# A change to a kernel

A Trainium2 kernel in raw Bass. Each change is traced through the code before it is run; then its result is given, and at the end why.

## The inputs

The reference program's inputs, by name, type and shape:

~~~text
L0_attn_x: float32 [8, 512, 256]
L0_attn_Wq: float32 [256, 256]
L0_attn_bq: float32 [256]
L0_attn_Wk: float32 [256, 256]
L0_attn_bk: float32 [256]
L0_attn_Wv: float32 [256, 256]
L0_attn_bv: float32 [256]
L0_attn_Wo: float32 [256, 256]
L0_attn_bo: float32 [256]
L0_ffn_expert_embeddings: float32 [8, 256]
L0_ffn_first_linear: float32 [8, 512, 256]
L0_ffn_second_linear: float32 [8, 256, 512]
L0_c: float32 [8, 256]
L0_wmod: float32 [256, 1536]
~~~

## The kernel

This version passes the check below. Parts that the changes do not touch are left out, as marked.

~~~python
from collections import namedtuple
from contextlib import ExitStack
import concourse.bass as bass
from concourse import mybir
F32 = mybir.dt.float32
F32R = mybir.dt.float32r
BF16 = mybir.dt.bfloat16
I32 = mybir.dt.int32
U32 = mybir.dt.uint32
ALU = mybir.AluOpType
ACT = mybir.ActivationFunctionType
AX = mybir.AxisListType
P = 128
BATCH, SEQ, D = 8, 512, 256
HEADS, HD = 16, 16
KH = D // P
# ... lines 17 to 19 left out
GROUPS = P // ROWS32
# ... lines 21 to 30 left out
MODS = 6
SA, CA, GA, SB, CB, GB = range(MODS)
Batch = namedtuple("Batch", "n h p")
def batch(h, p):
    return Batch(2 * h + p, h, p)
def full(ap):
    return ap.bitcast(F32)
def wait(eng, sem, value):
    if isinstance(value, int) and value <= 0:
        return
    eng.wait_ge(sem, value)
def steps(eng, step):
    last = BATCH // 2
# ... lines 44 to 53 left out
def adaln_kernel(nc, x, wqT, wkT, wvT, woT, biases, bo, embT, w1T, w2T, cT, wmod, out):
# ... lines 55 to 63 left out
    with ctx:
        def sb(name, shape, dt=F32):
# ... lines 66 to 73 stand in the diff
        neg_b = sb("neg_b", [P, 2, KH])
        bo_row = sb("bo_row", [1, D])
        ident = sb("ident", [P, P])
        same_head = sb("same_head", [P, P])
        head_sum = sb("head_sum", [P, KH, HEADS])
# ... lines 79 to 82 left out
        ones = sb("ones", [P, SEQ])
# ... lines 84 to 92 left out
        c_sb = sb("c_sb", [P, KH, BATCH])
        c_exp = sb("c_exp", [P, KH, BATCH])
        silu = sb("silu", [P, KH, BATCH])
        mod_T = sb("mod_T", [P, 4, KH, BATCH])
        bo_all = sb("bo_all", [P, D])
# ... lines 98 to 101 left out
        mv1 = sb("mv1", [P, TILES, 2])
# ... lines 103 to 150 left out
        def first(name, shape, dt=F32):
            return first_ctx.enter_context(nc.sbuf_tensor(name, shape, dt))
        q_bd = [first(f"q_bd{p}", [P, KH, 2, SEQ]) for p in range(2)]
        kT = [first(f"kT{p}", [P, KH, SEQ]) for p in range(2)]
        h1T = first("h1T", [P, KH, SEQ])
        q_exp = first("q_exp", [P, KH, SEQ])
        k_exp = first("k_exp", [P, KH, SEQ])
        kcum = first("kcum", [P, KH, SEQ])
        rden = [first(f"rden{p}", [P, KH, SEQ]) for p in range(2)]
        sT = [first(f"sT{r}", [P, HEADS, P]) for r in range(2)]
        v_pad = [first(f"v_pad{p}", [P, TILES, HEADS // 2, 4, HD]) for p in range(2)]
# ... lines 162 to 168 stand in the diff
        def pair(name, shape, dt=F32):
            return [sb(f"{name}{q}", shape, dt) for q in range(2)]
# ... lines 171 to 173 left out
        xg = pair("xg", [P, SLOT_TILES, ROW])
        aside = pair("aside", [P, SLOT_TILES, EXPERTS + D])
# ... lines 176 to 182 stand in the diff
        mod_abs = flat[1][:, 0:2 * D].rearrange("b (m d) -> b m d", m=2)
        mod_sign = flat[1][:, 2 * D:4 * D].rearrange("b (m d) -> b m d", m=2)
        bv_wide = sT[1][:, HEADS - KH:HEADS, :]
        two = [ctx.enter_context(nc.psum_tensor(f"bank{i}", [P, 512], F32)) for i in range(2)]
        quad = ctx.enter_context(nc.psum_tensor("quad", [P, GROUPS, 512], F32))
        last2 = [ctx.enter_context(nc.psum_tensor(f"bank{i}", [P, 512], F32)) for i in (6, 7)]
        bank = two + [quad[:, r, :] for r in range(GROUPS)] + last2
        ring = bank[0:2]
# ... lines 191 to 204 stand in the diff
            gap_on e2_on small oh_on carry_on sum_on slot_on slots_on lists_on row_on
            tok_on list_ld back_ld gT_mm x_hi_on x_lo_on m1_mm in_hi_on in_lo_on aside_on w_hi_on w_lo_on w_ld m2_mm y_on scat
        """.split()
        S = {n: sem(n) for n in names}
# ... lines 209 to 231 left out
        def loads_of(e, q):
            return 16 * (e // 2 + 1) if isinstance(e, int) else (e + 2 - q) * 8
        def tok(t):
            return slice(t * P, (t + 1) * P)
        def wide(ap, shape):
# ... lines 237 to 254 stand in the diff
            def load_ga(b):
                wait(sp, S["wog_on"], KH * (b.n - 1))
                sp.dma_start(ga_all[b.p][:, :], mod_dram[b.n, GA * D:(GA + 1) * D].partition_broadcast(P))\
                    .then_inc(ga_in[b.p], 16)
            def load_mod(b):
                wait(sp, rows_out, 32 * (b.n - 1))
                sp.dma_start(mod_all[b.p][:, :, :].rearrange("p m d -> p (m d)"),
                             mod_dram[b.n, SB * D:MODS * D].partition_broadcast(P))\
                    .then_inc(mod_in[b.p], 16)
            def spread_den(b):
                sp.wait_ge(S["den_on"], b.n + 1)
                sp.dma_start(den_dram[b.n], den_sb[:, :]).then_inc(den_out, 16)
                sp.wait_ge(den_out, 16 * (b.n + 1))
                wait(sp, S["rden_on"], b.n)
                sp.dma_start(den_flat[:, :], den_dram[b.n].rearrange("h (g t) -> (h g) t", g=P // HEADS))\
                    .then_inc(den_in, 16)
            def spread_rden(b):
                sp.wait_ge(S["rden_on"], b.n + 1)
                sp.dma_start(rden_dram[b.n].rearrange("h (g t) -> (h g) t", g=P // HEADS), rden_flat[:, :])\
                    .then_inc(rden_out, 16)
                sp.wait_ge(rden_out, 16 * (b.n + 1))
# ... lines 276 to 279 left out
            def load_expert(e, q):
                wait(sp, S["w_lo_on"], 2 * (e - 1) - 1)
                wait(sp, S["gT_mm"], KH * (e - 1))
                sp.dma_start(w1_sb[q][:, :, :], w1T[e].rearrange("(k p) i -> p k i", p=P))\
                    .then_inc(w1_in[q], 16)
                wait(sp, S["w_lo_on"], 2 * (e - 1))
                sp.dma_start(w2_sb[q][:, :, :], w2T[e].rearrange("(k p) d -> p k d", p=P))\
                    .then_inc(w2_in[q], 16)
# ... lines 288 to 297 stand in the diff
                if front:
                    if isinstance(front.n, int) and front.n == 0:
                        wait(sp, S["gate_on"], 4)
                        sp.dma_start(mod_dram, mod_sb[:, :, :].rearrange("b m d -> b (m d)"))\
                            .then_inc(S["mod_out"], 16)
                        wait(sp, S["mod_out"], 16)
# ... lines 304 to 306 left out
                if not attend and route:
                    wait(sp, S["sc_on"], TILES * 2 * BATCH)
# ... lines 309 to 312 left out
                if route:
                    sp.wait_ge(S["row_on"], 2 * (route.n + 1))
                    sp.dma_start(row_tiles[route.n, :, :, 0:ROW_G], h2[:, :, :]).then_inc(rows_out, 16)
# ... lines 316 to 322 left out
            wait(sp, S["scat"], 16 * LISTS)
            for p in range(2):
                wait(sp, x1_out[p], 16 * BATCH // 2)
        @block.gpsimd
        def _(gp):
            gp.memset(ident[:, :], 0.0).then_inc(S["ident_on"], 1)
            gp.memset(causal[:, :, :], 1.0).then_inc(S["mask_on"], 1)
            gp.memset(same_head[:, :], 1.0).then_inc(S["mask_on"], 1)
            gp.memset(ones[:, :], 1.0).then_inc(S["const_on"], 1)
            gp.memset(neg_half[:, :], -0.5).then_inc(S["const_on"], 1)
# ... lines 333 to 357 left out
            def norm1(b):
                hold(gp, S["mean1"], TILES * (b.n + 1))
                hold(gp, S["xn_on"], TILES * b.n)
                base = 4 * b.n
                gp.tensor_scalar(var1[:, :], mv1[:, :, 1], EPS, None, ALU.add).then_inc(S["rstd1_on"], 1)
                gp.tensor_scalar(negm1[:, :], mv1[:, :, 0], -1.0, None, ALU.mult).then_inc(S["rstd1_on"], 1)
                gp.wait_ge(S["rstd1_on"], base + 2)
                gp.tensor_tensor(rstd1[:, :], var1[:, :], neg_half[:, :], ALU.pow).then_inc(S["rstd1_on"], 1)
                gp.wait_ge(S["rstd1_on"], base + 3)
                gp.tensor_tensor(shift1[:, :], negm1[:, :], rstd1[:, :], ALU.mult).then_inc(S["rstd1_on"], 1)
# ... lines 368 to 389 left out
            def norm2(b):
                hold(gp, S["mean2"], TILES * (b.n + 1))
                hold(gp, S["xhat_on"], TILES * b.n)
                gp.tensor_scalar(var2[:, :], mv2[:, :, 1], EPS, None, ALU.add).then_inc(S["rstd2_on"], 1)
                gp.tensor_scalar(negm2[:, :], mv2[:, :, 0], -1.0, None, ALU.mult).then_inc(S["rstd2_on"], 1)
# ... lines 395 to 397 left out
                gp.tensor_tensor(shift2[:, :], negm2[:, :], rstd2[:, :], ALU.mult).then_inc(S["rstd2_on"], 1)
            def row_h(b):
# ... lines 400 to 407 left out
                gp.tensor_tensor(h2[:, :, 0:D], h2[:, :, 0:D],
                                 mod_all[b.p][:, 0, :].unsqueeze(1).to_broadcast(shape), ALU.add)\
                    .then_inc(S["row_on"], 1)
            def step(early, front, attend, route):
                if attend:
                    x_and_bias(attend)
                if route:
# ... lines 415 to 425 stand in the diff
                wait(gp, S["gT_mm"], KH * (e - 1))
                wait(gp, S["aside_on"], e - 1)
                gp.tensor_copy(list_in[q][:, :], tok_i[:, 0, bass.ds(SLOT_TILES * e, SLOT_TILES)])\
# ... lines 429 to 449 left out
            wait(gp, rows_out, 32 * BATCH)
            for p in range(2):
                wait(gp, x1_out[p], 16 * BATCH // 2)
# ... lines 453 to 461 left out
                scatter(e, e % 2)
        @block.scalar
# ... lines 464 to 473 stand in the diff
                for t in range(TILES):
                    act.activation(xn[:, t, :], x_sb[b.p][:, t, :], ACT.Identity,
                                   bias=shift1[:, t:t + 1], scale=rstd1[:, t:t + 1]).then_inc(S["xn_on"], 1)
# ... lines 477 to 486 stand in the diff
            def exp_min(w, out, k, source, done, count):
                act.activation(out[:, k, :], source[:, :], ACT.Relu, bias=neg_b[:, w, k:k + 1],
                               scale=-1.0).then_inc(S[done], 1)
                act.wait_ge(S[done], count + 1)
                act.activation(out[:, k, :], out[:, k, :], ACT.Exp, scale=-1.0).then_inc(S[done], 1)
# ... lines 492 to 502 stand in the diff
                for s in range(2):
                    act.activation(q_bd[b.p][:, :, s, :], qT[b.p][:, :, :], ACT.Copy,
                                   scale=of_head[:, s:s + 1]).then_inc(S["q_bd_on"], 1)
            def front_v(b):
                for r in range(2):
                    act.wait_ge(S["v_mm"], 2 * b.n + r + 1)
                    for t in range(2):
                        act.activation(v_pad[b.p][:, 2 * r + t, :, 0:4:3, :],
                                       V_BANK[r][:, t * D:(t + 1) * D]
                                       .rearrange("p (a b c) -> p a b c", b=2, c=HD), ACT.Copy)\
                            .then_inc(S["v_on"], 1)
            def front_kt(b, r):
                act.wait_ge(S["kt_mm"], 2 * b.n + r + 1)
                n = 2 if r == 0 else TILES - 3
                act.activation(k_tok[b.p][:, 2 * r:2 * r + n, :],
                               KT_BANK[r][:, 0:n * D].rearrange("p (t d) -> p t d", d=D), ACT.Copy)\
                    .then_inc(S["k_tok_on"], 1)
# ... lines 520 to 526 stand in the diff
                wait(act, S["h2_on"], b.n)
                for t in range(TILES):
                    act.activation(xhat[:, t, :], x1[b.p][:, t, :], ACT.Identity,
                                   bias=shift2[:, t:t + 1], scale=rstd2[:, t:t + 1]).then_inc(S["xhat_on"], 1)
            def route_h(b):
                if isinstance(b.n, int) and b.n == 0:
                    wait(act, S["modT_on"], 2)
                for j, k in enumerate(RH_ORDER):
                    act.wait_ge(S["rh_mm"], KH * b.n + j + 1)
                    act.activation(h2T[:, k, :], RH_BANK[k][:, :], ACT.Identity,
                                   bias=mod_T[:, 2, k, bass.ds(b.n, 1)],
                                   scale=mod_T[:, 3, k, bass.ds(b.n, 1)]).then_inc(S["h2T_on"], 1)
            def route_e(b):
                act.wait_ge(S["gap_on"], b.n + 1)
                act.activation(e2[:, :], gap[:, :], ACT.Exp).then_inc(S["e2_on"], 1)
# ... lines 542 to 548 stand in the diff
                        wait(act, S["of_on"], 2)
                    front_h(front)
# ... lines 551 to 553 left out
                if route:
                    normalise_x1(route)
# ... lines 556 to 570 stand in the diff
                for k in range(KH):
                    act.wait_ge(S["gT_mm"], KH * e + k + 1)
                    act.activation(x_hi[q][:, k, :], bank[k][:, :], ACT.Copy)\
                        .then_inc(S["x_hi_on"], 1)
                wait(act, S["y_on"], SLOT_TILES * (e - 1))
                act.activation(aside[q][:, :, :], xg[q][:, :, ROW_W:ROW], ACT.Copy).then_inc(S["aside_on"], 1)
            def weights_hi(e, q):
                wait(act, S["m2_mm"], SLOT_TILES * (e - 1))
                wait(act, w1_in[q], loads_of(e, q))
                act.activation(w1_hi[q][:, :, :], w1_sb[q][:, :, :], ACT.Copy).then_inc(S["w_hi_on"], 1)
                wait(act, w2_in[q], loads_of(e, q))
                act.activation(w2_hi[q][:, :, :], w2_sb[q][:, :, :], ACT.Copy).then_inc(S["w_hi_on"], 1)
# ... lines 583 to 601 left out
        def _(pe):
            mm = nc.tensor.matmul
            pe.wait_ge(S["silu_on"], 3)
# ... lines 605 to 637 stand in the diff
                    wait(pe, S["k_tok_on"], 2 * b.n)
                elif not isinstance(b.n, int) or b.n >= 3:
                    wait(pe, S["lists_on"], b.n - 2)
                for t in range(TILES):
# ... lines 642 to 689 stand in the diff
                for t in range(2 if r == 0 else TILES - 3):
                    for k in range(KH):
                        last = nc.tensor.transpose(KT_BANK[r][:, t * D + k * P:t * D + (k + 1) * P],
                                                   kT[b.p][:, k, tok(2 * r + t)], ident[:, :])
                last.then_inc(S["kt_mm"], 1)
            def front_den(b):
# ... lines 696 to 708 stand in the diff
                            wait(pe, S["masked"], 2 * (TILES * b.n + t) - 1 + r // 2)
                        at = slice(ROWS32 * r, ROWS32 * (r + 1))
                        last = mm(quad[:, r, k * 2 * P:(k + 1) * 2 * P].rearrange("p (s i) -> p s i", s=2),
                                  kT[b.p][at, k, tok(t)], q_bd[b.p][at, k, :, tok(t)], start=True, stop=True)
                        if k == KH - 1 and r % 2 == 1:
                            last.then_inc(S["sc_on"], 1)
            def numerator(b, t):
                pe.wait_ge(S["masked"], 2 * (TILES * b.n + t + 1))
                wait(pe, S["x1_on"], TILES * b.n + t)
                if t == 0:
                    pe.wait_ge(S["v_on"], 4 * (b.n + 1))
                else:
                    wait(pe, S["state_on"], (TILES - 1) * b.n + t)
                    for k in range(KH):
                        mm(o_bank[:, k * P:(k + 1) * P], state[(t - 1) % 2][:, k, :],
                           qT[b.p][:, k, tok(t)], start=True, stop=False, skip_group_check=True)
# ... lines 725 to 728 left out
            def heads_of(b, t, k):
                for h in range(HPH):
# ... lines 731 to 733 left out
                    last = mm(o_bank[at:at + 32, k * P:(k + 1) * P], pair[:, 32 * (h % 2):32 * (h % 2) + 32],
                              sT[t % 2][:, 4 * (h // 2) + 2 * k + h % 2, :], start=(t == 0 and h % 2 == 0), stop=(h % 2 == 1),
                              skip_group_check=True)
                if k == KH - 1:
                    last.then_inc(S["oT_mm"], 1)
            def update_state(b, t):
                if t == 0:
                    pe.wait_ge(S["k_tok_on"], 2 * (b.n + 1))
                    pe.wait_ge(S["v_on"], 4 * (b.n + 1))
                wait(pe, S["state_on"], (TILES - 1) * b.n + t)
                for k in range(KH):
                    last = mm(kv_bank[:, k * P:(k + 1) * P].rearrange("p (a b c) -> p a b c", b=2, c=HD),
# ... lines 746 to 756 left out
            def route_h(b, k, front):
                if k == 1:
                    pe.wait_ge(S["xhat_on"], TILES * (b.n + 1))
                    if front:
                        pe.wait_ge(S["k_on"], KH * front.n + 1)
                    else:
                        wait(pe, S["lists_on"], b.n)
                elif front:
                    pe.wait_ge(S["q_on"], KH * (front.n + 1))
                else:
                    wait(pe, S["k_tok_on"], 2 * BATCH)
# ... lines 768 to 779 left out
            def route_counts(b, front):
                pe.wait_ge(S["oh_on"], b.n + 1)
                wait(pe, S["carry_on"], b.n)
                if front:
                    pe.wait_ge(S["k_tok_on"], 2 * front.n + 1)
# ... lines 785 to 794 left out
            def route_lists(b):
                pe.wait_ge(S["slots_on"], b.n + 1)
                for c in range(2 * TILES):
                    last = mm(LIST_BANK[:, 0:3 * LISTS], in_slot[:, c, :],
                              in_list[:, c, :, :].rearrange("p a l -> p (a l)"), start=(c == 0),
# ... lines 800 to 816 stand in the diff
                    scores(attend, 1)
                if front:
                    front_q(front, 0)
                if attend:
                    update_state(attend, 1)
                    numerator(attend, 0)
                    scores(attend, 2)
# ... lines 824 to 905 left out
        def _(dve):
            v = nc.vector
            v.memset(v_pad[0][:, :, :, :, :], 0.0).then_inc(S["zero_v"], 1)
            dve.wait_ge(S["c_neg"], 1)
            v.tensor_scalar(c_exp[:, :, :], c_exp[:, :, :], 1.0, None, ALU.add).then_inc(S["silu_on"], 1)
            dve.wait_ge(S["silu_on"], 1)
            v.reciprocal(c_exp[:, :, :], c_exp[:, :, :]).then_inc(S["silu_on"], 1)
            dve.wait_ge(S["silu_on"], 2)
            v.tensor_tensor(silu[:, :, :], c_sb[:, :, :], c_exp[:, :, :], ALU.mult).then_inc(S["silu_on"], 1)
            v.memset(v_pad[1][:, :, :, :, :], 0.0).then_inc(S["zero_v"], 1)
# ... lines 916 to 918 left out
            v.memset(head_sum[:, :, :], 0.0).then_inc(S["head_on"], 1)
            dve.wait_ge(S["mask_on"], 5)
            dve.wait_ge(S["const_on"], 8)
            v.tensor_copy(causal_bf[:, :], causal[:, 0, :])
            v.tensor_reduce(odd_head[:, :], same_head[:, :].rearrange("p (g s d) -> p g s d", s=2, d=HD)[:, :, 1, 0],
                            AX.X, ALU.add).then_inc(S["of_on"], 1)
            dve.wait_ge(S["of_on"], 1)
            v.tensor_copy(of_head[:, 1:2], odd_head[:, :])
            v.tensor_scalar(of_head[:, 0:1], odd_head[:, :], -1.0, 1.0, ALU.mult, ALU.add)\
                .then_inc(S["of_on"], 1)
            dve.wait_ge(S["head_on"], 1)
# ... lines 930 to 964 stand in the diff
                v.tensor_scalar(mod_sign[:, :, :], gates, 0.0, 2.0, ALU.is_ge, ALU.mult)\
                    .then_inc(S["gate_on"], 1)
                dve.wait_ge(S["gate_on"], 3)
                v.tensor_scalar(mod_abs[:, :, :], mod_abs[:, :, :], 0.25, None, ALU.max)\
                    .then_inc(S["bias_on"], 1)
# ... lines 970 to 987 stand in the diff
                    v.bn_stats(stat1[:, t, :], x_sb[b.p][:, t, :]).then_inc(S["stats1"], 1)
                hold(dve, S["stats1"], TILES * (b.n + 1))
                for t in range(TILES):
                    v.bn_aggr(mv1[:, t, :], stat1[:, t, :]).then_inc(S["mean1"], 1)
# ... lines 992 to 1002 stand in the diff
                dve.wait_ge(S["k_on"], KH * b.n + k + 1)
                wait(dve, S["den_mm"], b.n)
                v.tensor_tensor_scan(kcum[:, k, :], ones[:, :], kT[b.p][:, k, :], 0.0,
                                     ALU.mult, ALU.add).then_inc(S["kcum_on"], 1)
# ... lines 1007 to 1010 left out
            def normalise(b, t):
# ... lines 1012 to 1015 left out
                v.tensor_tensor(oT[t % 2][:, :, :], o_bank[:, 0:KH * P].rearrange("p (k i) -> p k i", k=KH),
                                rden[b.p][:, :, tok(t)], ALU.mult).then_inc(S["oT_on"], 1)
            def mask(b, t):
                if t == 0 and isinstance(b.n, int) and b.n == 0:
                    wait(dve, S["mod_out"], 16)
                wait(dve, S["oT_mm"], TILES * b.n + t - 1)
                for a in range(2):
                    dve.wait_ge(S["sc_on"], 2 * (TILES * b.n + t) + a + 1)
                    v.tensor_tensor(sT[t % 2][:, 8 * a:8 * (a + 1), :].rearrange("p (r s) i -> p r (s i)", s=2),
                                    quad[:, 2 * a:2 * a + 2, :].rearrange("p r (k c) -> p (r k) c", k=KH),
                                    causal[:, :, :].rearrange("p s i -> p (s i)").unsqueeze(1)
                                    .to_broadcast([P, 4, 2 * P]), ALU.mult).then_inc(S["masked"], 1)
# ... lines 1028 to 1046 left out
            def chain(b):
                done = [0]
# ... lines 1049 to 1092 left out
            def keep_carry(b):
# ... lines 1094 to 1098 left out
                v.tensor_tensor(carry[:, :], carry[:, :], tiles_sum[:, :], ALU.add).then_inc(S["carry_on"], 1)
            def route_slots(b, mark):
# ... lines 1101 to 1104 left out
                v.scalar_tensor_tensor(out=slot[:, :, :], in0=count, scalar=float(CAP), in1=slot[:, :, :],
                                       op0=ALU.is_le, op1=ALU.mult).then_inc(S["slot_on"], 1)
# ... lines 1107 to 1112 left out
            def route_places(b, mark):
# ... lines 1114 to 1128 left out
                for c in range(2 * TILES):
                    ins = v.tensor_scalar(in_slot[:, c, :], iota_128[:, :],
                                          part_f[:, 0, c // 2, c % 2:c % 2 + 1], None, ALU.is_equal)
                ins.then_inc(S["slots_on"], 1)
            def route_lists(b):
# ... lines 1134 to 1151 stand in the diff
                    q_max(front, 1)
                if attend:
                    mask(attend, 1)
                if front:
                    k_max(front, 0)
                    q_max(front, 0)
# ... lines 1158 to 1178 left out
                if route:
                    done, mark = chain(route)
# ... lines 1181 to 1283 left out
~~~

## The check

Each version is built for the chip and then run in the instruction-level simulator with its race detector on. The run must end, and the outputs must be finite and agree with the reference within bounds. A version can fail by a data race, a semaphore race, a deadlock, NaN or inf, wrong values, a read of memory that it has not written, or a refusal by the build. The simulator fills memory that was never written with NaN and refuses most reads of bytes that still belong to an earlier tile. The race detector takes semaphore waits and drains, with what follows from them, as order. Queue order serves between TensorE's matmuls and transposes, except in the row-tile case below; on another engine it does not order a compute instruction's write after an earlier compute instruction's read, whatever the distance. It also counts as data races, when nothing orders them, two engines on one PSUM bank and 32-partition quadrant, reads included; two matmuls from different row tiles of one tiling mode into one bank and quadrant; and two Pool instructions in which different Q7 cores both read or both write the same 16 partitions, the cores being counted from each operand's start partition. A wait on an engine's compute instruction covers its earlier compute instructions. Most reads of SBUF or PSUM bytes last written under another tensor's name are refused, padding included.

## Change 1, to the kernel above

~~~diff
--- before.py
+++ after.py
@@ -66,8 +66,7 @@
             return ctx.enter_context(nc.sbuf_tensor(name, shape, dt))
         def sem(name):
             return ctx.enter_context(nc.semaphore(name))
-        wo_sb = sb("wo_sb", [P, KH, D])
-        wqkv_hi, wqkv_lo = (sb(f"wqkv_{part}", [P, 3, KH, D], F32R) for part in ("hi", "lo"))
+        wq_sb, wk_sb, wv_sb, wo_sb = (sb(f"w{c}_sb", [P, KH, D]) for c in "qkvo")
         emb_sb = sb("emb_sb", [P, KH, EXPERTS])
         bias_in = sb("bias_in", [P, 3, KH])
         bias_p1 = sb("bias_p1", [P, 2, KH])
@@ -162,7 +161,6 @@
         qT = [first(f"qT{p}", [P, KH, SEQ]) for p in range(2)]
         k_tok = [first(f"k_tok{p}", [P, TILES - 1, D]) for p in range(2)]
         den_sb = first("den_sb", [HEADS, SEQ])
-        h1_hi, h1_lo = (first(f"h1_{part}", [P, KH, SEQ], F32R) for part in ("hi", "lo"))
         xhat = first("xhat", [P, TILES, D])
         qk = kcum
         first_ctx.close()
@@ -176,7 +174,6 @@
         x_hi, x_lo = pair("x_hi", [P, KH, CAP], F32R), pair("x_lo", [P, KH, CAP], F32R)
         in_hi, in_lo = pair("in_hi", [P, IB, CAP], F32R), pair("in_lo", [P, IB, CAP], F32R)
         y_sb = x1
-        wqkv_sb = [rden[j // 2][:, j % 2, :].rearrange("p (k d) -> p k d", k=KH) for j in range(3)]
         wmod_sb = [qT[0], qT[1], kT[0]]
         flat = [sT[r][0:BATCH, :, :].rearrange("b h i -> b (h i)") for r in range(2)]
         mod_sb = flat[0][:, 0:MODS * D].rearrange("b (m d) -> b m d", m=MODS)
@@ -191,14 +188,22 @@
         kv_bank = last2[0]
         o_bank = last2[1]
         Q_ORDER, RH_ORDER = (1, 0), (1, 0)
-        Q_BANK, K_BANK, RH_BANK = (ring[0], ring[0]), (ring[1], ring[1]), (ring[0], ring[1])
-        V_BANK, KT_BANK = (ring[1], ring[0]), (ring[1], ring[0])
-        DEN_BANK, LOGIT_BANK, COUNT_BANK, LIST_BANK = ring[0], ring[0], ring[1], ring[1]
+        RH_BANK, V_BANK, KT_BANK = (ring[0], ring[1]), (ring[1], ring[0]), (ring[1], ring[0])
+        LOGIT_BANK, COUNT_BANK, LIST_BANK = ring[0], ring[1], ring[1]
+        MOD_BANK = (bank[4], bank[6], bank[7])
+        def is_first(b):
+            return isinstance(b.n, int) and b.n == 0
+        def q_bank(b, k):
+            return bank[2 + k] if is_first(b) else ring[0]
+        def k_bank(b, k):
+            return bank[4 + k] if is_first(b) else ring[1]
+        def den_bank(b):
+            return bank[2] if is_first(b) else ring[0]
         names = """
-            w_in c_in mod_out ident_on mask_on const_on of_on zero_v c_neg silu_on mod_mm
+            w_in wo_in c_in mod_out ident_on mask_on const_on of_on zero_v c_neg silu_on mod_mm
             mod_ev gate_on mod_t modT_on bias_on bvw_on bo_mm bo_on
             stats1 mean1 rstd1_on xn_on h_mm q_mm k_mm v_mm kt_mm den_mm
-            h1T_on h1_hi_on h1_lo_on qkv_hi_on qkv_lo_on q_expd q_on k_expd k_on v_on k_tok_on
+            h1T_on q_expd q_on k_expd k_on v_on k_tok_on
             kcum_on qk_on den_on rden_on head_on
             q_bd_on sc_on masked oT_mm oT_on kv_mm state_on wo_mm wog_on bog_on xb_on x1_on
             stats2 mean2 rstd2_on xhat_on h2_on rh_mm lg_mm count_mm list_mm h2T_on logits_on top_on topi_on
@@ -237,18 +242,20 @@
             return ap.to_broadcast(shape)
         @block.sync
         def _(sp):
-            sp.dma_start(c_sb[:, :, :], cT.rearrange("(k p) b -> p k b", p=P)).then_inc(S["c_in"], 16)
-            for j in range(3):
+            def load_wmod(j):
                 sp.dma_start(wmod_sb[j][:, :, :],
                              wmod[:, j * 2 * D:(j + 1) * 2 * D].rearrange("(k p) m -> p k m", p=P))\
                     .then_inc(wmod_in[j], 16)
+            sp.dma_start(c_sb[:, :, :], cT.rearrange("(k p) b -> p k b", p=P)).then_inc(S["c_in"], 16)
+            load_wmod(0)
             def load_weights():
-                loads = [(wqkv_sb[0], wqT), (wqkv_sb[1], wkT), (wqkv_sb[2], wvT), (wo_sb[:, :, :], woT),
-                         (emb_sb[:, :, :], embT)]
-                for to, of in loads:
-                    sp.dma_start(to, of.rearrange("(k p) m -> p k m", p=P)).then_inc(S["w_in"], 16)
                 sp.dma_start(bias_in[:, :, :], biases).then_inc(S["w_in"], 16)
-                sp.dma_start(bo_row[:, :], bo.rearrange("(a d) -> a d", a=1)).then_inc(S["w_in"], 16)
+                for to, of in ((wq_sb, wqT), (wk_sb, wkT), (wv_sb, wvT)):
+                    sp.dma_start(to[:, :, :], of.rearrange("(k p) m -> p k m", p=P)).then_inc(S["w_in"], 16)
+            def load_later_weights():
+                for to, of in ((wo_sb, woT), (emb_sb, embT)):
+                    sp.dma_start(to[:, :, :], of.rearrange("(k p) m -> p k m", p=P)).then_inc(S["wo_in"], 16)
+                sp.dma_start(bo_row[:, :], bo.rearrange("(a d) -> a d", a=1)).then_inc(S["wo_in"], 16)
             def load_x(b):
                 wait(sp, S["xb_on"], b.n - 1)
                 sp.dma_start(x_sb[b.p][:, :, :], x_tiles[b.n]).then_inc(x_in[b.p], 16)
@@ -288,10 +295,15 @@
             def step(early, front, attend, route):
                 if attend:
                     spread_rden(attend)
-                if early:
+                if early and isinstance(early.n, int) and early.n == 0:
                     load_x(early)
-                    if isinstance(early.n, int) and early.n == 0:
-                        load_weights()
+                    load_weights()
+                    load_x(batch(0, 1))
+                    load_wmod(1)
+                    load_wmod(2)
+                    load_later_weights()
+                elif early and not (isinstance(early.n, int) and early.n == 1):
+                    load_x(early)
                 if route:
                     sp.wait_ge(S["x1_on"], TILES * (route.n + 1))
                     sp.dma_start(out_tiles[route.n], x1[route.p][:, :, :]).then_inc(x1_out[route.p], 16)
@@ -415,11 +427,13 @@
                     norm2(route)
                 if attend:
                     gate_weights(attend)
+                if early and not attend:
+                    norm1(early)
                 if front:
                     q_times_kcum(front)
                 if route:
                     row_h(route)
-                if early:
+                if early and attend:
                     norm1(early)
             steps(gp, step)
             def gather(e, q):
@@ -464,10 +478,6 @@
         def _(act):
             act.wait_ge(S["c_in"], 16)
             act.activation(c_exp[:, :, :], c_sb[:, :, :], ACT.Exp, scale=-1.0).then_inc(S["c_neg"], 1)
-            def split_weights():
-                wait(act, S["w_in"], 16 * 7)
-                for j in range(3):
-                    act.activation(wqkv_hi[:, j, :, :], wqkv_sb[j], ACT.Copy).then_inc(S["qkv_hi_on"], 1)
             def normalise_x(b):
                 act.wait_ge(S["rstd1_on"], 4 * (b.n + 1))
                 wait(act, S["h_mm"], KH * b.n)
@@ -477,10 +487,6 @@
             def front_h(b):
                 for k in range(KH):
                     act.wait_ge(S["h_mm"], KH * b.n + k + 1)
-                    act.activation(h1_hi[:, k, :], ring[k][:, :], ACT.Identity,
-                                   bias=mod_T[:, 0, k, bass.ds(b.n, 1)],
-                                   scale=mod_T[:, 1, k, bass.ds(b.n, 1)]).then_inc(S["h1_hi_on"], 1)
-                for k in range(KH):
                     act.activation(h1T[:, k, :], ring[k][:, :], ACT.Identity,
                                    bias=mod_T[:, 0, k, bass.ds(b.n, 1)],
                                    scale=mod_T[:, 1, k, bass.ds(b.n, 1)]).then_inc(S["h1T_on"], 1)
@@ -492,11 +498,11 @@
             def exp_q(b, k):
                 done = KH * b.n + Q_ORDER.index(k)
                 act.wait_ge(S["q_mm"], done + 1)
-                exp_min(0, q_exp, k, Q_BANK[k], "q_expd", 2 * done)
+                exp_min(0, q_exp, k, q_bank(b, k), "q_expd", 2 * done)
             def exp_k(b, k):
                 done = KH * b.n + k
                 act.wait_ge(S["k_mm"], done + 1)
-                exp_min(1, k_exp, k, K_BANK[k], "k_expd", 2 * done)
+                exp_min(1, k_exp, k, k_bank(b, k), "k_expd", 2 * done)
             def spread_q(b):
                 act.wait_ge(S["q_on"], KH * (b.n + 1))
                 wait(act, S["sc_on"], TILES * 2 * (b.n - 1))
@@ -520,7 +526,7 @@
             def front_den(b):
                 act.wait_ge(S["den_mm"], b.n + 1)
                 wait(act, den_out, 16 * b.n)
-                act.activation(den_sb[:, :], DEN_BANK[0:HEADS, :], ACT.Copy).then_inc(S["den_on"], 1)
+                act.activation(den_sb[:, :], den_bank(b)[0:HEADS, :], ACT.Copy).then_inc(S["den_on"], 1)
             def normalise_x1(b):
                 act.wait_ge(S["rstd2_on"], 4 * (b.n + 1))
                 wait(act, S["rh_mm"], KH * b.n)
@@ -542,7 +548,6 @@
             def step(early, front, attend, route):
                 if front:
                     if isinstance(front.n, int) and front.n == 0:
-                        split_weights()
                         wait(act, S["modT_on"], 1)
                         wait(act, S["bias_on"], 2)
                         wait(act, S["zero_v"], 2)
@@ -556,15 +561,21 @@
                     route_h(route)
                 if front:
                     exp_k(front, 1)
+                    if is_first(front):
+                        normalise_x(early)
                     front_v(front)
                 if route:
                     route_e(route)
                 if front:
                     front_kt(front, 0)
-                    front_den(front)
-                    front_kt(front, 1)
+                    if is_first(front):
+                        front_kt(front, 1)
+                        front_den(front)
+                    else:
+                        front_den(front)
+                        front_kt(front, 1)
                     spread_q(front)
-                if early:
+                if early and not (front and is_first(front)):
                     normalise_x(early)
             steps(act, step)
             def turn_rows(e, q):
@@ -605,33 +616,47 @@
             def modulate(j):
                 pe.wait_ge(wmod_in[j], 16)
                 for k in range(KH):
-                    last = mm(bank[4 + j][0:BATCH, :], silu[:, k, :], wmod_sb[j][:, k, :],
+                    last = mm(MOD_BANK[j][0:BATCH, :], silu[:, k, :], wmod_sb[j][:, k, :],
                               start=(k == 0), stop=(k == KH - 1))
                 last.then_inc(S["mod_mm"], 1)
+            def turn_modulation(to, first):
+                for j in range(2):
+                    for k in range(KH):
+                        last = nc.tensor.transpose(to[:, (j * KH + k) * BATCH:(j * KH + k + 1) * BATCH],
+                                                   mod_sb[:, first + j, k * P:(k + 1) * P],
+                                                   ident[0:BATCH, 0:BATCH])
+                last.then_inc(S["mod_t"], 1)
+            def project_biases():
+                pe.wait_ge(S["bvw_on"], KH)
+                pe.wait_ge(S["wo_in"], 16 * 3)
+                for k in range(KH):
+                    mm(bank[7][:, 0:D], bv_wide[:, k, :], wo_sb[:, k, :], start=(k == 0), stop=False)
+                mm(bank[7][:, 0:D], ones[0:1, 0:P], bo_row[:, :], start=False, stop=True).then_inc(S["bo_mm"], 1)
             modulate(0)
-            modulate(1)
             pe.wait_ge(S["ident_on"], 2)
             pe.wait_ge(S["mod_ev"], 2)
-            for j in range(2):
-                for k in range(KH):
-                    last = nc.tensor.transpose(bank[3][:, (j * KH + k) * BATCH:(j * KH + k + 1) * BATCH],
-                                               mod_sb[:, j, k * P:(k + 1) * P], ident[0:BATCH, 0:BATCH])
-            last.then_inc(S["mod_t"], 1)
-            modulate(2)
-            pe.wait_ge(S["gate_on"], 1)
-            for j in range(2):
-                for k in range(KH):
-                    last = nc.tensor.transpose(bank[7][:, (j * KH + k) * BATCH:(j * KH + k + 1) * BATCH],
-                                               mod_sb[:, SB + j, k * P:(k + 1) * P], ident[0:BATCH, 0:BATCH])
-            last.then_inc(S["mod_t"], 1)
-            pe.wait_ge(S["bvw_on"], KH)
-            pe.wait_ge(S["w_in"], 16 * 7)
+            turn_modulation(bank[3], SA)
+            pe.wait_ge(S["w_in"], 16 * 4)
             pe.wait_ge(S["const_on"], 2)
-            for k in range(KH):
-                mm(bank[2][:, 0:D], bv_wide[:, k, :], wo_sb[:, k, :], start=(k == 0), stop=False)
-            mm(bank[2][:, 0:D], ones[0:1, 0:P], bo_row[:, :], start=False, stop=True).then_inc(S["bo_mm"], 1)
             pe.wait_ge(S["mask_on"], 5)
             pe.wait_ge(S["head_on"], 3)
+            def first_step(b):
+                front_h(b, 0)
+                front_h(b, 1)
+                pe.wait_ge(S["h1T_on"], KH)
+                for m in (1, 0):
+                    project(q_bank(b, m), wq_sb, m).then_inc(S["q_mm"], 1)
+                    project(k_bank(b, 1 - m), wk_sb, 1 - m).then_inc(S["k_mm"], 1)
+                modulate(1)
+                front_v(b, 0, None)
+                modulate(2)
+                front_v(b, 1, None)
+                front_kt(b, 0)
+                front_kt(b, 1)
+                pe.wait_ge(S["gate_on"], 1)
+                turn_modulation(bank[6], SB)
+                front_den(b)
+                project_biases()
             def front_h(b, k):
                 if k == 0:
                     pe.wait_ge(S["xn_on"], TILES * (b.n + 1))
@@ -642,48 +667,42 @@
                     last = nc.tensor.transpose(ring[k][:, tok(t)], xn[:, t, k * P:(k + 1) * P],
                                                ident[:, :])
                 last.then_inc(S["h_mm"], 1)
-            def project(to, b, j, m):
-                def part(w, h, first=False, last=False):
-                    for k in range(KH):
-                        ins = mm(to[:, :], w[:, j, k, m * P:(m + 1) * P], h[:, k, :],
-                                 start=(first and k == 0), stop=(last and k == KH - 1))
-                    return ins
-                part(wqkv_hi, h1_hi, first=True)
-                part(wqkv_lo, h1_hi)
-                pe.wait_ge(S["h1_lo_on"], KH * (b.n + 1))
-                return part(wqkv_hi, h1_lo, last=True)
+            def project(to, w, m):
+                for k in range(KH):
+                    last = mm(to[:, :], w[:, k, m * P:(m + 1) * P], h1T[:, k, :],
+                              start=(k == 0), stop=(k == KH - 1))
+                return last
             def front_q(b, m):
                 if m == 1:
-                    if isinstance(b.n, int) and b.n == 0:
-                        wait(pe, S["qkv_lo_on"], 3)
-                    pe.wait_ge(S["h1_hi_on"], KH * (b.n + 1))
-                    pe.wait_ge(S["h1T_on"], KH * b.n + 1)
+                    pe.wait_ge(S["h1T_on"], KH * (b.n + 1))
                 else:
                     pe.wait_ge(S["q_on"], KH * b.n + 1)
-                project(Q_BANK[m], b, 0, m).then_inc(S["q_mm"], 1)
+                project(q_bank(b, m), wq_sb, m).then_inc(S["q_mm"], 1)
             def front_k(b, m, route):
                 if m == 1:
                     pe.wait_ge(S["k_on"], KH * b.n + 1)
                     if route:
                         pe.wait_ge(S["h2T_on"], KH * route.n + 1)
-                if m == 0:
-                    pe.wait_ge(S["h1T_on"], KH * (b.n + 1))
-                project(K_BANK[m], b, 1, m).then_inc(S["k_mm"], 1)
+                project(k_bank(b, m), wk_sb, m).then_inc(S["k_mm"], 1)
             def front_v(b, r, route):
-                if r == 0:
+                if is_first(b):
+                    pass
+                elif r == 0:
                     pe.wait_ge(S["k_on"], KH * (b.n + 1))
                 elif route:
                     pe.wait_ge(S["logits_on"], route.n + 1)
                 else:
                     pe.wait_ge(S["q_on"], KH * (b.n + 1))
                 for t in range(2):
-                    for i, (h, w) in enumerate(((h1_hi, wqkv_hi), (h1_lo, wqkv_hi), (h1_hi, wqkv_lo))):
-                        for k in range(KH):
-                            last = mm(V_BANK[r][:, t * D:(t + 1) * D], h[:, k, tok(2 * r + t)],
-                                      w[:, 2, k, :], start=(i == 0 and k == 0), stop=(i == 2 and k == KH - 1))
+                    for k in range(KH):
+                        last = mm(V_BANK[r][:, t * D:(t + 1) * D], h1T[:, k, tok(2 * r + t)],
+                                  wv_sb[:, k, :], start=(k == 0), stop=(k == KH - 1))
                 last.then_inc(S["v_mm"], 1)
             def front_kt(b, r):
-                if r == 0:
+                if is_first(b):
+                    wait(pe, S["k_on"], KH)
+                    pe.wait_ge(S["v_on"], 2 * r + 2)
+                elif r == 0:
                     pe.wait_ge(S["v_on"], 4 * b.n + 2)
                 else:
                     pe.wait_ge(S["den_on"], b.n + 1)
@@ -696,13 +715,15 @@
                 pe.wait_ge(S["v_on"], 4 * (b.n + 1))
                 pe.wait_ge(S["qk_on"], KH * (b.n + 1))
                 for k in range(KH):
-                    last = mm(DEN_BANK[0:HEADS, :], head_sum[:, k, :], qk[:, k, :], start=(k == 0),
+                    last = mm(den_bank(b)[0:HEADS, :], head_sum[:, k, :], qk[:, k, :], start=(k == 0),
                               stop=(k == KH - 1))
                 last.then_inc(S["den_mm"], 1)
             def scores(b, t):
                 if t == 0:
                     pe.wait_ge(S["q_bd_on"], 2 * (b.n + 1))
                     pe.wait_ge(S["k_on"], KH * (b.n + 1))
+                    if is_first(b):
+                        wait(pe, S["den_on"], 1)
                 for k in range(KH):
                     for r in range(GROUPS):
                         if k == 0 and r % 2 == 0:
@@ -800,17 +821,21 @@
                               stop=(c == 2 * TILES - 1))
                 last.then_inc(S["list_mm"], 1)
             def step(early, front, attend, route):
+                if front and is_first(front):
+                    first_step(front)
+                    return
                 if front:
                     front_h(front, 0)
+                if attend:
+                    scores(attend, 0)
+                if front:
                     front_h(front, 1)
-                if attend:
-                    scores(attend, 0)
                 if route:
                     out_project(route, 3)
+                if front:
+                    front_q(front, 1)
                 if attend:
                     update_state(attend, 0)
-                if front:
-                    front_q(front, 1)
                 if front:
                     front_k(front, 0, route)
                 if attend:
@@ -930,35 +955,36 @@
             for k in range(KH):
                 v.tensor_copy(head_sum[:, k, k * HPH:(k + 1) * HPH], same_head[:, 0:P:HD])\
                     .then_inc(S["head_on"], 1)
-            def setup():
-                for j in range(3):
-                    dve.wait_ge(S["mod_mm"], j + 1)
-                    v.tensor_copy(mod_sb[:, 2 * j:2 * j + 2, :],
-                                  bank[4 + j][0:BATCH, :].rearrange("b (m d) -> b m d", m=2))\
-                        .then_inc(S["mod_ev"], 1)
-                    if j == 0:
-                        dve.wait_ge(S["mod_ev"], 1)
-                        v.tensor_scalar(mod_sb[:, CA, :], mod_sb[:, CA, :], 1.0, None, ALU.add)\
-                            .then_inc(S["mod_ev"], 1)
-                        dve.wait_ge(S["w_in"], 16 * 7)
-                        v.tensor_scalar(bias_p1[:, :, :], bias_in[:, 0:2, :], 1.0, None, ALU.add)\
-                            .then_inc(S["bias_on"], 1)
-                        v.tensor_scalar(neg_b[:, :, :], bias_in[:, 0:2, :], -1.0, None, ALU.mult)\
-                            .then_inc(S["bias_on"], 1)
-                        for k in range(KH):
-                            v.tensor_scalar(bv_wide[:, k, :], ones[:, 0:P], bias_in[:, 2, k:k + 1], None,
-                                            ALU.mult).then_inc(S["bvw_on"], 1)
-                        dve.wait_ge(S["mod_t"], 1)
-                        v.tensor_copy(mod_T[:, 0:2, :, :],
-                                      bank[3][:, 0:2 * KH * BATCH]
-                                      .rearrange("p (j k b) -> p j k b", j=2, k=KH)).then_inc(S["modT_on"], 1)
+            def keep_modulation(j):
+                dve.wait_ge(S["mod_mm"], j + 1)
+                v.tensor_copy(mod_sb[:, 2 * j:2 * j + 2, :],
+                              MOD_BANK[j][0:BATCH, :].rearrange("b (m d) -> b m d", m=2))\
+                    .then_inc(S["mod_ev"], 1)
+            def keep_turned(source, n):
+                dve.wait_ge(S["mod_t"], n + 1)
+                v.tensor_copy(mod_T[:, 2 * n:2 * n + 2, :, :],
+                              source[:, 0:2 * KH * BATCH].rearrange("p (j k b) -> p j k b", j=2, k=KH))\
+                    .then_inc(S["modT_on"], 1)
+            def setup_front():
+                keep_modulation(0)
+                dve.wait_ge(S["mod_ev"], 1)
+                v.tensor_scalar(mod_sb[:, CA, :], mod_sb[:, CA, :], 1.0, None, ALU.add)\
+                    .then_inc(S["mod_ev"], 1)
+                keep_turned(bank[3], 0)
+                dve.wait_ge(S["w_in"], 16 * 4)
+                v.tensor_scalar(bias_p1[:, :, :], bias_in[:, 0:2, :], 1.0, None, ALU.add)\
+                    .then_inc(S["bias_on"], 1)
+                v.tensor_scalar(neg_b[:, :, :], bias_in[:, 0:2, :], -1.0, None, ALU.mult)\
+                    .then_inc(S["bias_on"], 1)
+                for k in range(KH):
+                    v.tensor_scalar(bv_wide[:, k, :], ones[:, 0:P], bias_in[:, 2, k:k + 1], None,
+                                    ALU.mult).then_inc(S["bvw_on"], 1)
+            def setup_gates():
+                keep_modulation(1)
+                keep_modulation(2)
                 dve.wait_ge(S["mod_ev"], 4)
                 v.tensor_scalar(mod_sb[:, CB, :], mod_sb[:, CB, :], 1.0, None, ALU.add)\
                     .then_inc(S["gate_on"], 1)
-                dve.wait_ge(S["mod_t"], 2)
-                v.tensor_copy(mod_T[:, 2:4, :, :],
-                              bank[7][:, 0:2 * KH * BATCH]
-                              .rearrange("p (j k b) -> p j k b", j=2, k=KH)).then_inc(S["modT_on"], 1)
                 gates = mod_sb[:, GA:MODS:GB - GA, :]
                 v.scalar_tensor_tensor(out=mod_abs[:, :, :], in0=gates, scalar=-1.0, in1=gates,
                                        op0=ALU.mult, op1=ALU.max).then_inc(S["gate_on"], 1)
@@ -970,18 +996,10 @@
                 dve.wait_ge(S["bias_on"], 3)
                 v.scalar_tensor_tensor(out=gates, in0=mod_sign[:, :, :], scalar=-1.0, in1=mod_abs[:, :, :],
                                        op0=ALU.add, op1=ALU.mult).then_inc(S["gate_on"], 1)
+            def setup_biases():
+                keep_turned(bank[6], 1)
                 dve.wait_ge(S["bo_mm"], 1)
-                v.tensor_copy(bo_all[:, :], bank[2][:, 0:D]).then_inc(S["bo_on"], 1)
-            def split_weights():
-                for j in range(3):
-                    dve.wait_ge(S["qkv_hi_on"], j + 1)
-                    v.tensor_tensor(wqkv_lo[:, j, :, :], wqkv_sb[j], full(wqkv_hi[:, j, :, :]), ALU.subtract)\
-                        .then_inc(S["qkv_lo_on"], 1)
-            def h_low(b):
-                for k in range(KH):
-                    dve.wait_ge(S["h1T_on"], KH * b.n + k + 1)
-                    v.tensor_tensor(h1_lo[:, k, :], h1T[:, k, :], full(h1_hi[:, k, :]), ALU.subtract)\
-                        .then_inc(S["h1_lo_on"], 1)
+                v.tensor_copy(bo_all[:, :], bank[7][:, 0:D]).then_inc(S["bo_on"], 1)
             def early_stats(b):
                 dve.wait_ge(x_in[b.p], 16 * (b.h + 1))
                 for t in range(TILES):
@@ -992,11 +1010,11 @@
             def q_max(b, k):
                 done = KH * b.n + Q_ORDER.index(k)
                 dve.wait_ge(S["q_expd"], 2 * done + 2)
-                v.scalar_tensor_tensor(out=qT[b.p][:, k, :], in0=Q_BANK[k][:, :], scalar=bias_p1[:, 0, k:k + 1],
+                v.scalar_tensor_tensor(out=qT[b.p][:, k, :], in0=q_bank(b, k)[:, :], scalar=bias_p1[:, 0, k:k + 1],
                                        in1=q_exp[:, k, :], op0=ALU.add, op1=ALU.max).then_inc(S["q_on"], 1)
             def k_max(b, k):
                 dve.wait_ge(S["k_expd"], 2 * KH * b.n + 2 * k + 2)
-                v.scalar_tensor_tensor(out=kT[b.p][:, k, :], in0=K_BANK[k][:, :],
+                v.scalar_tensor_tensor(out=kT[b.p][:, k, :], in0=k_bank(b, k)[:, :],
                                        scalar=bias_p1[:, 1, k:k + 1], in1=k_exp[:, k, :],
                                        op0=ALU.add, op1=ALU.max).then_inc(S["k_on"], 1)
             def k_sum(b, k):
@@ -1134,18 +1152,27 @@
                 dve.wait_ge(S["list_mm"], b.n + 1)
                 v.tensor_tensor(lists[:, :, :], LIST_BANK[:, 0:3 * LISTS].rearrange("p (a l) -> p a l", a=3),
                                 lists[:, :, :], ALU.add).then_inc(S["lists_on"], 1)
+            def first_step(early, b):
+                setup_front()
+                early_stats(early)
+                q_max(b, 1)
+                k_max(b, 0)
+                k_sum(b, 0)
+                q_max(b, 0)
+                k_max(b, 1)
+                k_sum(b, 1)
+                setup_gates()
+                setup_biases()
             def step(early, front, attend, route):
+                if front and is_first(front):
+                    first_step(early, front)
+                    return
                 if attend:
                     invert_den(attend)
                     mask(attend, 0)
                 if route:
                     residual(route, 3)
                     mean2(route)
-                if front:
-                    if isinstance(front.n, int) and front.n == 0:
-                        setup()
-                        split_weights()
-                    h_low(front)
                 if attend:
                     keep_state(attend, 0)
                 if front:
~~~

### Trace

1. Inventory, in diff order.
- Weights: `wqkv_hi/lo` go; `wq_sb`, `wk_sb`, `wv_sb` come, F32 [P, 2, 256].
- `h1_hi/h1_lo` and `wqkv_sb` (a view of `rden`) go. `wmod_sb = [qT[0], qT[1], kT[0]]` stays as a context line.
- Banks: `MOD_BANK` is banks 4, 6, 7. For batch 0, q uses banks 2/3, k uses banks 4/5, den uses bank 2. Later batches use the ring.
- Semaphores: `wo_in` is added, the hi/lo ones go.
- SP: `load_wmod(0)` is issued first; the first step issues x0, weights, x1, `load_wmod(1)`, `load_wmod(2)`, later weights.
- Pool: `norm1(early)` moves before `q_times_kcum` when nothing attends.
- ACT: weight split and the hi activation go; `normalise_x(early)` moves before `front_v` for batch 0; `front_kt(1)` comes before `front_den`.
- PE: `modulate(1)`, `modulate(2)` and bias projection move into `first_step`, after the q/k projections; `project` is plain fp32; later steps are reordered.
- DVE: `setup` is split; `setup_gates` and `setup_biases` move after `q_max`/`k_max`/`k_sum`.

2. Space. Per partition, removed: `wqkv_hi/lo` 2·3·2·256·4 = 12288 bytes and `h1_hi/lo` 2·2·512·4 = 8192 bytes. Added: three weights of 2048 = 6144 bytes. The total shrinks.

3. Operands. `project` multiplies F32 `w[:, k, m*P:(m+1)*P]` by F32 `h1T[:, k, :]`, N = 512, into one bank. `h1T` is written by ACT and awaited with `h1T_on >= KH*(b.n+1)`. The weights are DMA-written; PE waits for `w_in >= 64`, and four DMAs (bias_in, wq, wk, wv) give 64, so the full count is required. `wo_in >= 48` covers wo, emb and bo_row. All loads are complete before their reads.

4. Banks 3 and 4 in batch 0. Does the q projection into bank 3 overwrite the turned modulation before DVE reads it? PE waits for `h1T_on >= 2`; ACT made those only after `wait(act, S["modT_on"], 1)`, which DVE raises on reading bank 3. Bank 4 held `modulate(0)`; PE waits for `mod_ev >= 2`, raised after the copy out. Both are ordered.

5. Ring in batch 0. `front_v(b, 0, None)` writes ring[1] with only `pass` for a wait, but both ring banks were last read by the ACT activations counted in `h1T_on`, already awaited. `front_kt(b, 0)` waits for `v_on >= 2`, `front_kt(b, 1)` for 4. These close.

6. Can the new order deadlock? DVE: `setup_front` needs `mod_mm` 1, `mod_t` 1, `w_in` 64; PE reaches the first two with no more from DVE than `silu_on` 3 and `mod_ev` 2, and SP's DMAs give `w_in` 64. `early_stats` needs x1, issued by SP in its first step. `q_max` and `k_max` need ACT's exponentials, which need the PE projections. ACT's `normalise_x(early)` needs `rstd1_on` 8, from Pool's moved `norm1`, which needs `mean1` 8, raised before `q_max`. `setup_gates` needs `mod_mm` 3, and PE runs `modulate(2)` before any wait on gates. `gate_on >= 1` is then met and `turn_modulation` follows. No cycle appears in the printed lines.

7. The storage of `wmod_sb`. Slot 0 is `qT[0]`: `modulate(0)` reads it before `mod_mm` 1, and DVE's `q_max(b, 1)` comes after `keep_modulation(0)`, which waits for that. Slot 1 is `qT[1]`: batch 1 writes it in the next DVE step, after `keep_modulation(1)` waited for `mod_mm` 2. Both are ordered.

8. Slot 2 is `kT[0]`, the k result of batch 0 (p = 0). Who writes it in the first step?
- SP: `load_wmod(2)` writes all of `kT[0]`, [P, 2, 512], with no wait on anything DVE does.
- DVE: `k_max(b, 0)` and `k_max(b, 1)` write `kT[b.p][:, k, :]` with b.p = 0 after `dve.wait_ge(S["k_expd"], 2)`, then 4.
Does anything order DMA and DVE? `k_expd` comes from ACT after `k_mm`; `k_mm` comes from `project`, whose waits are `w_in`, `h1T_on` and the constants. None of them includes `wmod_in[2]` or `mod_mm` 3. The x0 and weights DMAs are issued earlier on the same queue, but the Trainium skill's DMA page says completion is not FIFO per issuing engine, and the waits here are for earlier DMAs anyway. The old `setup()` waited for `mod_mm` 3 before any `k_max`; that wait now sits in `setup_gates`, after both. Write against write on `kT[0]` is unordered.

9. The reader of slot 2. PE `modulate(2)` waits for `wmod_in[2] >= 16` and reads `wmod_sb[2][:, k, :]`. Before it PE ran `front_v(b, 0, None)`, which for batch 0 waits on nothing from DVE; `wait(pe, S["k_on"], KH)` stands only in `front_kt`, later. So this read also races with both `k_max` writes. `k_sum` reads `kT[0]` as well, on the other side of the same DMA. Either DMA wins and k of batch 0 is lost, or DVE wins and the gate modulation is computed from k. No timing outside a narrow window gives right values for both.

10. Remaining places. Bank 6 is read by DVE in `keep_turned(bank[6], 1)` and is next written by PE's `update_state` of batch 0, whose printed waits are `k_tok_on`, `v_on` and `state_on` 0; that order is doubtful, with some waits in left-out lines. Bank 7 has the same shape with `o_bank`, but `numerator` waits for `masked` 2, raised by DVE after `setup_biases`, so it is ordered.

11. Weighing. The unordered pair on `kT[0]` between the `load_wmod(2)` DMA and DVE's `k_max` exists on every schedule and is met in the first step, before any output could be compared. Wrong values would be its consequence later. The expected first report is a data race in SBUF on `kT[0]`.

Verdict before the run: it fails with a data race (chance of passing: 3 in 100).

### Result

The version failed with a data race.

~~~text
RaceCondition: Single-core race (core 0)
WRITE(mv1) without proper synchronization with prior op READ(mv1) which is Pool instruction #21, but this WRITE is only synchronized with Pool instructions through #20.
Prior Instruction I-466 :  PL TensorScalarPtr wait:S[mean1]>=4 out=[dt.float32@var1_set:[[4, 128], [1, 4]]] in=[dt.float32@mv1_set+1:[[8, 128], [2, 4]], 0.00001] op0=AluOpType.add reverse0=False op1=AluOpType.bypass reverse1=False apply_transpose=False is_tensor_scalar_addr=False is_scalar_tensor_tensor=False is_tensor_tensor_scan=False negate_second_output=False  update:S[rstd1_on]++1
Current Instruction I-3780 : DVE BNStatsAggregate wait:S[stats1]>=8 out=[dt.float32@mv1_set:[[8, 128], [1, 2]]] in=[dt.float32@stat1_set:[[24, 128], [1, 6]]]  update:S[mean1]++1
~~~

## Trying a fix

DVE's `bn_aggr` (I-3780, `stats1` 8, batch 1) overwrites `mv1`; Pool's `var1` instruction (I-466, #21, `mean1` 4) reads it in batch 0's `norm1`. The removed `h_low` waited for `h1T_on`, which followed `xn_on` and `rstd1_on`. `first_step` runs `early_stats` after `setup_front`, which waits for none of these. `mv1` has two Pool readers, counted 4(n-1)+1 and 4(n-1)+2, so batch n needs `rstd1_on` 4n-2, placed before the overwrite. The same slip, overwriting without waiting for the previous user, stands twice more. `kT[0]` (step 8) is written by `k_max` before `modulate(2)` is done; `kT[1]` is first written one step later. Bank 6 (step 10) is still read by `keep_turned` when batch 0's `update_state` writes it; `modT_on` 2 counts that read.

~~~diff
--- before.py
+++ after.py
@@ -175,5 +175,5 @@
         in_hi, in_lo = pair("in_hi", [P, IB, CAP], F32R), pair("in_lo", [P, IB, CAP], F32R)
         y_sb = x1
-        wmod_sb = [qT[0], qT[1], kT[0]]
+        wmod_sb = [qT[0], qT[1], kT[1]]
         flat = [sT[r][0:BATCH, :, :].rearrange("b h i -> b (h i)") for r in range(2)]
         mod_sb = flat[0][:, 0:MODS * D].rearrange("b (m d) -> b m d", m=MODS)
@@ -760,4 +760,6 @@
             def update_state(b, t):
                 if t == 0:
+                    if is_first(b):
+                        wait(pe, S["modT_on"], 2)
                     pe.wait_ge(S["k_tok_on"], 2 * (b.n + 1))
                     pe.wait_ge(S["v_on"], 4 * (b.n + 1))
@@ -1005,4 +1007,5 @@
                 for t in range(TILES):
                     v.bn_stats(stat1[:, t, :], x_sb[b.p][:, t, :]).then_inc(S["stats1"], 1)
+                wait(dve, S["rstd1_on"], 4 * b.n - 2)
                 hold(dve, S["stats1"], TILES * (b.n + 1))
                 for t in range(TILES):
~~~

Batch 1 now waits for both Pool reads, which need only `mean1` 4, so no cycle arises. `kT[1]` has the same shape and is next written after `mod_mm` 3. PE issues the second turn before it waits for `modT_on` 2, so DVE can reach it. No space is added. The remaining risk is left-out Pool or PE code that relied on `w_in` covering `wo_sb`, or another order that the old setup supplied. Chance of passing: 77 in 100.

The patched version failed with a data race.

~~~text
RaceCondition: Single-core race (core 0)
READ(qT0) without proper synchronization with prior op WRITE(qT0) which is DVE instruction #42, but this READ is only synchronized with DVE instructions through #41.
Prior Instruction I-3793 : DVE TensorScalarPtr wait:S[q_expd]>=4 out=[dt.float32@qT0_set:[[1024, 128], [1, 512]]] in=[dt.float32@quad_set:[[2048, 128], [1, 512]], dt.float32@bias_p1_set:[[4, 128], [1, 1]], dt.float32@q_exp_set:[[1024, 128], [1, 512]]] op0=AluOpType.add reverse0=False op1=AluOpType.max reverse1=False apply_transpose=False is_tensor_scalar_addr=False is_scalar_tensor_tensor=True is_tensor_tensor_scan=False negate_second_output=False  update:S[q_on]++1
[cut]
~~~

### A second try, on top of the first

The first fault is gone: the `mv1` report no longer appears, and one behind it shows. The prior instruction, I-3793, waits for `q_expd` 4, reads `quad` at offset 0 (bank 2) and writes the first half of `qT0`: it is `q_max(b, 0)` of batch 0. The reader is cut off. In `first_step` the data instructions run `q_max` 1, `k_max` 0, `k_sum` 0, `q_max` 0, so #42 is this write and #41 is `k_sum(b, 0)`, which raises `kcum_on` to 1. The reader is therefore likely Pool's left-out `q_times_kcum`, whose wait on `kcum_on` likely stood for q as well. The later steps print `k_max`, then `q_max(front, 0)`, with `k_sum` likely after both. The change's own order in `first_step` broke that. Placing `q_max(b, 0)` before `k_sum(b, 0)` makes `kcum_on` 1 cover both halves of q.

~~~diff
--- before.py
+++ after.py
@@ -1161,6 +1161,6 @@
                 q_max(b, 1)
                 k_max(b, 0)
+                q_max(b, 0)
                 k_sum(b, 0)
-                q_max(b, 0)
                 k_max(b, 1)
                 k_sum(b, 1)
~~~

`q_max(b, 0)` needs only the exponentials of q, which ACT makes from `q_mm` 2 and for which PE waits on nothing from `k_sum`; so the swap adds no cycle, count or space. A wait on `kcum_on` 1 or 2 then covers both `q_max` writes. The cut reader could be another one, and left-out Pool lines may hide a further lost order, such as one on `wo_sb`. Chance of passing: 80 in 100.

The patched version passed the check.

The run confirms that the three hunks of the first try and the swap pass together; none was tested alone, and the patched version was not run on a chip. It cures the race on `mv1` by waiting for just its two Pool reads. The swap gives up the overlap of `k_sum(b, 0)` with the wait for `q_expd` 4. That `q_times_kcum` was the reader of `qT0`, relying on `kcum_on`, was a guess at left-out lines, as was the position of the old `early_stats` call implied in the first try.

## Why change 1 failed

The deciding rule is in the check: semaphore waits and drains, with what follows from them, are order. A write to a single buffer must therefore be ordered after the other engine's last read of it, directly or through a chain. The chain from `h_low` protected `mv1` before the change, if it stood before `early_stats`, whose old call is left out.

For the second fault the same rule holds the other way round: a wait on a DVE instruction covers the earlier ones of that engine, and no later one.

A chip is exposed too, since the Trainium skill's architecture page says engines run independently and meet only through semaphores. Batch 0 could then be normalised with batch 1's statistics.

The trace in hindsight. The forecast was right, but by a cause other than the reported one. Steps 8 and 9 decided it on `kT[0]`. That race follows from the printed waits, though no message names it, and the patched version removes it with `kT[1]`.

Step 11 is false: "The expected first report is a data race in SBUF on `kT[0]`"; the report is on `mv1`. Step 6 followed `mean1` and `rstd1_on` for deadlock but never asked about overwriting, nor whether swapping `k_sum(b, 0)` and `q_max(b, 0)` took cover from a reader of `qT0`.

Step 1, "`load_wmod(0)` is issued first", is false: the `c_sb` load precedes it. Its inventory of DVE also leaves out the removed `h_low`, whose wait on `h1T_on` mattered here.

Step 9's two outcomes are not the only ones: if the load and `modulate(2)` both finish before the `k_max` writes, both values are right, and no printed line shows that this window is narrow.

Step 10's doubt about bank 6 leaned on left-out lines; the patched version adds `wait(pe, S["modT_on"], 2)`. No message settles it.

To carry over. When a block carrying waits is removed or work is placed earlier, check for each reused buffer that its next write is still ordered, directly or through other waits, after the other engine's reads of the old contents, as well as that each reader is ordered after its writer. When two instructions of one engine change places, check who counted on the first by waiting for the second.
